# A change to a kernel

A Trainium2 kernel in raw Bass. Each change is traced through the code before it is run; then its result is given, and at the end why.

## The inputs

From the reference program:

~~~python
kernel_name = 'mk_recurrent_d1_jaxref_r2_9564ea'
_drawn_inputs = setup_inputs
def setup_inputs(seed: int=0):
    np.random.seed(seed)
    _w = jnp.asarray
    def _L0_attn_setup():
        import jax, jax.numpy as jnp
        import numpy as np
        D_MODEL = 1024
        N_HEADS = 16
        HEAD_DIM = D_MODEL // N_HEADS
        SCALE = HEAD_DIM ** (-0.5)
        key = jax.random.key(seed)
        ks = jax.random.split(key, 9)
        B, L, D = (4, 2048, D_MODEL)
        s = 1.0 / np.sqrt(D)
        inp = {'x': jax.random.normal(ks[0], (B, L, D), dtype=jnp.float32)}
        inp['Wq'] = jax.random.normal(ks[1], (D, D), dtype=jnp.float32) * s
        inp['bq'] = jnp.zeros((D,), dtype=jnp.float32)
        inp['Wk'] = jax.random.normal(ks[2], (D, D), dtype=jnp.float32) * s
        inp['bk'] = jnp.zeros((D,), dtype=jnp.float32)
        inp['Wv'] = jax.random.normal(ks[3], (D, D), dtype=jnp.float32) * s
        inp['bv'] = jnp.zeros((D,), dtype=jnp.float32)
        inp['Wo'] = jax.random.normal(ks[4], (D, D), dtype=jnp.float32) * s
        inp['bo'] = jnp.zeros((D,), dtype=jnp.float32)
        return inp
    _L0_attn_in = _L0_attn_setup()
    def _L0_ffn_setup():
        import jax, jax.numpy as jnp
        import numpy as np
        E = 8
        K = 2
        CAP = 256
        H = 1024
        F = 4096
        key = jax.random.key(seed)
        ks = jax.random.split(key, 6)
        inp = {'hidden_states': jax.random.normal(ks[0], (2, 512, H), jnp.float32), 'router_w': jax.random.normal(ks[1], (E, H), jnp.float32) * (0.01 / np.sqrt(H)), 'w1': jax.random.normal(ks[2], (F, H), jnp.float32) * (1.0 / np.sqrt(H)), 'b1': jax.random.normal(ks[3], (F,), jnp.float32) * 0.01, 'w2': jax.random.normal(ks[4], (H, F), jnp.float32) * (1.0 / np.sqrt(F)), 'b2': jax.random.normal(ks[5], (H,), jnp.float32) * 0.01}
        return inp
    _L0_ffn_in = _L0_ffn_setup()
    _d = {'L0_attn_x': _L0_attn_in['x'], 'L0_attn_Wq': _L0_attn_in['Wq'], 'L0_attn_bq': _L0_attn_in['bq'], 'L0_attn_Wk': _L0_attn_in['Wk'], 'L0_attn_bk': _L0_attn_in['bk'], 'L0_attn_Wv': _L0_attn_in['Wv'], 'L0_attn_bv': _L0_attn_in['bv'], 'L0_attn_Wo': _L0_attn_in['Wo'], 'L0_attn_bo': _L0_attn_in['bo'], 'L0_ffn_router_w': _L0_ffn_in['router_w'], 'L0_ffn_w1': _L0_ffn_in['w1'], 'L0_ffn_b1': _L0_ffn_in['b1'], 'L0_ffn_w2': _L0_ffn_in['w2'], 'L0_ffn_b2': _L0_ffn_in['b2']}
    _x0 = _d['L0_attn_x']
    _d['L0_attn_x'] = jax.random.normal(jax.random.fold_in(jax.random.key(seed), 1), (4, 1024, 1024), dtype=_x0.dtype)
    del _x0
    return _d
def setup_inputs(seed=0):
    import zlib
    import numpy as np
    out = dict(_drawn_inputs(seed))
    spreads = {'L0_attn_bq': (0.0, 0.432),
     'L0_attn_bk': (0.0, 0.333),
     'L0_attn_bv': (0.0, 0.1),
     'L0_attn_bo': (0.0, 2.0)}
    factors = {'L0_ffn_b1': 8.0, 'L0_ffn_b2': 8.0}
    for name, (base, spread) in spreads.items():
        noise = np.random.default_rng([zlib.crc32(name.encode()), seed]).standard_normal(out[name].shape)
        drawn = base * np.exp(spread * noise) if base else spread * noise
        out[name] = jnp.asarray(drawn.astype(out[name].dtype))
    for name, factor in factors.items():
        out[name] = (out[name] * factor).astype(out[name].dtype)
    return out
~~~

## The kernel

This version passes the check below. Parts that the changes do not touch are left out, as marked.

~~~python
from contextlib import ExitStack
import numpy as np
import concourse.bass as bass
from concourse import mybir
F32 = mybir.dt.float32
F16 = mybir.dt.float16
I32 = mybir.dt.int32
U32 = mybir.dt.uint32
ALU = mybir.AluOpType
ACT = mybir.ActivationFunctionType
AX = mybir.AxisListType
ds = bass.ds
P = 128
TOKENS, D, F = 4096, 1024, 4096
SEQ = 1024
EXPERTS, TOPK, CAPACITY = 8, 2, 256
# ... lines 17 to 19 left out
TILES = TOKENS // P
TOKEN_BLOCKS = TOKENS // 512
SEQ_TILES = SEQ // P
CH = D // P
SLOTS = EXPERTS * CAPACITY
SLOT_TILES = SLOTS // P
BLOCK = 512
# ... lines 27 to 39 left out
HI, LO = 0, 1
# ... lines 41 to 62 left out
def apart(eng):
    eng.nop(nofuse=True)
def build(nc, x, x_t, w_kv, router, w_up, w_down, b_k, b_v, b_q, b_o, b_1, b_2, out):
    kvs_dram = nc.dram_tensor("kvs_dram", (CH, P, WIDE), F32, kind="Internal").ap()
# ... lines 67 to 75 left out
    win_dram = kvs_dram.rearrange("c p s -> p c s")
    with ExitStack() as ctx:
# ... lines 78 to 91 left out
        kv_hl = part(9, 1).bitcast(F16).rearrange("p (h e) -> p h e", h=2)
        window = [part(10 + u, 1).rearrange("p (c s) -> p c s", c=CH) for u in range(2)]
# ... lines 94 to 98 left out
        spare = sb("spare", [P, BLOCK], F32)
# ... lines 100 to 152 left out
        def table(at, name_dims, **dims):
            n = int(np.prod(list(dims.values())))
            at += 1024 * CH
            return xnT_f[:, at:at + n].rearrange(name_dims, **dims)
        N4 = TOPK * EXPERTS * TILES
        by_choice = dict(k=TOPK, e=EXPERTS, t=TILES)
        totals = table(0, "p (k e t) -> p k e t", **by_choice)
        running = table(N4, "p (k e t) -> p k e t", **by_choice)
        place = table(2 * N4, "p (k e t) -> p k e t", **by_choice)
        run_mask = table(3 * N4, "p (a t) -> p a t", a=TOPK * EXPERTS, t=TILES)
        top_v = table(4 * N4, "p (t e) -> p t e", t=TILES, e=EXPERTS)
        top_i = table(4 * N4 + 256, "p (t e) -> p t e", t=TILES, e=EXPERTS).bitcast(U32)
        chosen = xnT_f[:, 1024 * CH + 4 * N4 + 512:1024 * CH + 4 * N4 + 768].bitcast(F16)\
            .rearrange("p (k e t) -> p k e t", **by_choice)
        sums_x = table(4 * N4 + 768, "p (t e) -> p t e", t=TILES, e=EXPERTS + 1)
        iota_i = xnT_f[:, 1024 * CH + 4 * N4 + 1100:1024 * CH + 4 * N4 + 1100 + P].bitcast(I32)
        ones_f = xnT_f[:, 1024 * CH + 4 * N4 + 1300:1024 * CH + 4 * N4 + 1300 + P]
        top_f = table(4 * N4 + 1500, "p (k t) -> p k t", k=TOPK, t=TILES)
        by_expert = [xnT_f[:, 12288 + BLOCK * u:12288 + BLOCK * (u + 1)] for u in range(2)]
        ident_f = xnT_f[:, 13312:13312 + EXPERTS + 1]
        xt_in = [part(2 + 4 * u, 4).rearrange("p (c t) -> p c t", c=CH) for u in range(2)]
        EARLY, SOON = TOKEN_BLOCKS - 2, TOKEN_BLOCKS + 1
        kv_stage = ([xnT_f[:, 1024 * c:1024 * (c + 1)] for c in range(EARLY)]
                    + [xnT_f[:, 13824 + 1024 * c:13824 + 1024 * (c + 1)] for c in range(SOON - EARLY)]
# ... lines 177 to 179 left out
        before = xnT_f[:, 13568:13568 + P // 2].bitcast(F16)
# ... lines 181 to 183 left out
        upto = [spare[:, P * 3 + P // 2 * u:P * 3 + P // 2 * (u + 1)].bitcast(F16) for u in range(2)]
        rw_f = sb("rw_f", [P, CH, EXPERTS + 1], F32)
        rw_sum = sb("rw_sum", [P, EXPERTS], F32)
        routing = sb("routing", [P, 2 * TILES * EXPERTS + 2 * TOPK * TILES], F32)
        logits = routing[:, 0:TILES * EXPERTS].rearrange("p (t e) -> p t e", e=EXPERTS)
        small = routing[:, TILES * EXPERTS:2 * TILES * EXPERTS].rearrange("p (n t) -> p n t", t=TILES)
        keep, prob = (routing[:, 2 * TILES * EXPERTS + u * TOPK * TILES:2 * TILES * EXPERTS + (u + 1) * TOPK * TILES]
                      .rearrange("p (k t) -> p k t", k=TOPK) for u in range(2))
        kvq.append(routing[:, 0:BLOCK].rearrange("p (r s) -> p r s", r=2))
        bq_c = sb("bq_c", [P, CH], F32)
# ... lines 194 to 199 stand in the diff
        act_scratch = sb("act_scratch", [P, 1], F16)
# ... lines 201 to 210 left out
        loops_i = sb("loops_i", [P, 2], I32)
# ... lines 212 to 218 left out
        zeros_ready, sums_w_done = sem("zeros_ready"), sem("sums_w_done")
        const_ready = sem("const_ready")
        router_loaded, biases_loaded = sem("router_loaded"), sem("biases_loaded")
# ... lines 222 to 224 left out
        scores_done, scores_read, logits_done = sem("scores_done"), sem("scores_read"), sem("logits_done")
        logits_read = sem("logits_read")
        wkv_loaded = [sem(f"wkv_loaded{q}") for q in range(WL)]
        wkv_hi, wkv_ready = sem("wkv_hi"), sem("wkv_ready")
# ... lines 229 to 232 left out
        tables_ready, meta_ready, select_ready = sem("tables_ready"), sem("meta_ready"), sem("select_ready")
# ... lines 234 to 239 left out
        kx_ready, kxhi_ready, kxlo_ready = sem("kx_ready"), sem("kxhi_ready"), sem("kxlo_ready")
        stage_done, stage_dve, stage_act = sem("stage_done"), sem("stage_dve"), sem("stage_act")
        proj_done, proj_read = sem("proj_done"), sem("proj_read")
        kexp_ready, phik_ready = sem("kexp_ready"), sem("phik_ready")
        kv_ready, kvhi_ready, kvlo_ready = sem("kv_ready"), sem("kvhi_ready"), sem("kvlo_ready")
        win_ready, win_stored = sem("win_ready"), sem("win_stored")
        tail_stored = sem("tail_stored")
# ... lines 247 to 289 left out
        def slots(k, name):
            at = (k // (2 * GROUPS)) * 2 * BLOCK + (name[0] == "2") * BLOCK
# ... lines 292 to 329 left out
        def scores(u):
            return bank[2][0:EXPERTS + 1, u * BLOCK:(u + 1) * BLOCK]
        def by_token(u):
            n = (BLOCK // P) * (EXPERTS + 1)
            return bank[0][:, u * BLOCK:u * BLOCK + n].rearrange("p (t e) -> p t e", e=EXPERTS + 1)
# ... lines 335 to 341 stand in the diff
            copy(xT[u][:, s // 2, c, :], both[:, :, 0, :])
# ... lines 343 to 349 stand in the diff
                c = slice(CH // 2 * half, CH // 2 * (half + 1))
                sp.dma_start(xt_in[b % 2][:, c, :], x_t[b][:, c, :]).then_inc((xt_late if half else xt_loaded)[b % 2], 16)
            def load_wkv(q):
                if q >= WL:
                    sp.wait_ge(wkv_ready, q - WL + 1)
# ... lines 355 to 363 left out
            for b, weights in ((2, (1, 2)), (3, (3, 4)), (4, (5, 6)), (5, (7, 8)), (6, (9, 10, 11)), (7, (12, 13, 14, 15))):
                for half in range(2):
                    load_xt(b, half)
                    for q in weights[half::2] if b < TOKEN_BLOCKS - 1 else weights * half:
                        load_wkv(q)
            sp.wait_ge(wkv_ready, SOON + 1)
            sp.dma_start(bk_row, b_k.to_broadcast((P, D))).then_inc(rows_loaded, 16)
            sp.wait_ge(wkv_ready, SOON + 2)
# ... lines 372 to 380 stand in the diff
                apart(sp)
                sp.dma_start(x_in[u], x_tiles[(t + 2) % TILES]).then_inc(kx_loaded[u], 16)
                at = sp.value_load(start_i[0:1, ds(t, 1)], min_val=0, max_val=SLOTS)
                sp.wait_ge(win_ready, t + 2)
                sp.wait_ge(win_stored, 16 * t + 32)
                sp.wait_ge(tail_stored, 16 * tails + 16)
                apart(sp)
                sp.dma_start(win_dram[:, :, ds(at, P)], window[u]).then_inc(win_stored, 16)
            for t in range(2):
                tile(t, t)
            with sp.Fori(1, pairs) as g:
# ... lines 392 to 425 left out
            def load_row(src):
                sp.dma_start(b_row, src.to_broadcast((P, D))).then_inc(row_loaded, 16)
# ... lines 428 to 438 left out
            sp.wait_ge(proj_done, 8 * pairs)
            for a in range(US - 1):
                load_up_op(a)
            sp.wait_ge(stage_act, 4 * pairs + 2)
            sp.wait_ge(stage_dve, 6 * pairs + 2)
# ... lines 444 to 449 left out
            at = sp.value_load(start_i[0:1, ds(last, 1)], min_val=0, max_val=SLOTS)
            sp.wait_ge(win_ready, last + 2)
            sp.wait_ge(win_stored, 16 * last + 32)
            apart(sp)
            sp.dma_start(win_dram[:, :, ds(at, P)], window[0]).then_inc(sums_stored, 16)
# ... lines 455 to 544 left out
        def _(pool):
            ch = Chain(pool, pool_consts)
            ch.step(nc.gpsimd.memset(rw_f[:, :, EXPERTS:EXPERTS + 1], 1.0))
# ... lines 548 to 570 left out
                                    compare_op=ALU.not_equal, fill=-1.0, base=0, channel_multiplier=1)
            for u in range(2):
# ... lines 573 to 580 stand in the diff
                kind, n, c = UNITS[u]
                src = w_up[n] if kind == "up" else w_down[n].rearrange("p (b c) n -> p b (c n)", b=4)
# ... lines 583 to 588 left out
            def up_unit(u):
                w11, w12, w22, w21 = (unit_at(u)[:, b, :] for b in range(4))
                pool.wait_ge(sum_loaded[u % 3], 16 * (u // 3 + 1))
                nc.gpsimd.tensor_tensor(w21, w11, w21, ALU.subtract).then_inc(sum_made, 1)
                pool.wait_ge(sum_made, 4 * u + 1)
                nc.gpsimd.tensor_tensor(w22, w22, w21, ALU.subtract).then_inc(sum_made, 1)
                pool.wait_ge(sum_made, 4 * u + 2)
                nc.gpsimd.tensor_tensor(w11, w22, w11, ALU.add).then_inc(sum_made, 1)
                nc.gpsimd.tensor_tensor(w12, w12, w22, ALU.subtract).then_inc(sum_made, 1)
            def down_unit(u):
                w11, w12, w22, w21 = (unit_at(u)[:, b, :] for b in range(4))
                pool.wait_ge(sum_loaded[u % 3], 16 * (u // 3 + 1))
                nc.gpsimd.tensor_tensor(w12, w22, w12, ALU.subtract).then_inc(sum_made, 1)
# ... lines 602 to 604 left out
                nc.gpsimd.tensor_tensor(w22, w22, w11, ALU.subtract).then_inc(sum_made, 1)
                nc.gpsimd.tensor_tensor(w21, w21, w11, ALU.subtract).then_inc(sum_made, 1)
# ... lines 607 to 615 left out
            pool.wait_ge(kvlo_ready, 6)
# ... lines 617 to 635 left out
            for i, n in enumerate((0, 1, 2, 3, 4, 5, 6, 8)):
                if n > FFN_GROUPS - 1:
                    save_s(FFN_GROUPS - 1, FIRST_SUMS + LAST_SUMS)
                for p in range(8):
                    pool.wait_ge(down_done, 28 * n + 4 * min(p, 6) + 4)
                    if p < 4:
                        t = 4 * i + p
                        pool.indirect_dma_start(
                            meta_dram, bass.IndirectOffsetOnAxis(ap=slot_i[:, t:t + 1].bitcast(U32), axis=0),
                            meta[:, t, :], None, bounds_check=SLOTS - 1, oob_is_err=False).then_inc(meta_stored, 16)
# ... lines 646 to 680 left out
            for i in range(PAIRS):
# ... lines 682 to 687 stand in the diff
            def copy(dst, src):
                return nc.scalar.activation(dst, src, ACT.Copy)
            for b, weights in enumerate(WKV_BEHIND):
                act.wait_ge(scores_done, b + 1)
                if b >= 2:
                    act.wait_ge(logits_done, b - 1)
                nc.scalar.activation(by_expert[b % 2][0:EXPERTS + 1, :], scores(b % 2), ACT.Copy).then_inc(scores_read, 1)
                if b == TOKEN_BLOCKS - 2:
# ... lines 696 to 698 left out
                for q in weights:
                    high_wkv(q)
                if b == TOKEN_BLOCKS - 2:
                    for h in (HI, LO):
# ... lines 703 to 724 stand in the diff
                    at = nc.s_assert_within(kept + n * P, 0, SLOTS)
                    for h in (HI, LO):
# ... lines 727 to 733 stand in the diff
                    e = slice(half * BLOCK, (half + 1) * BLOCK)
                    nc.scalar.activation(k_exp[:, e], k_raw[:, e], ACT.Exp)
# ... lines 736 to 743 stand in the diff
                    if s == 0 and not first:
                        exp_k(1)
                if first:
                    exp_k(0)
                    exp_k(1)
                    zero_columns()
                def high_x():
                    act.wait_ge(kx_ready, t + 3)
                    nc.scalar.activation(x_hl[u][:, HI, :], x_in[u], ACT.Copy, scale=XS).then_inc(kxhi_ready, 1)
                if not first:
                    high_x()
                for half in range(2):
                    act.wait_ge(kv_ready, 2 + 2 * t + half + 1)
                    if first:
                        act.wait_ge(tail_stored, 16 * tails + 16)
                    e = slice(half * BLOCK, (half + 1) * BLOCK)
# ... lines 760 to 767 stand in the diff
            act.wait_ge(biases_loaded, 32)
# ... lines 769 to 863 left out
            def gate_weights():
                act.wait_ge(scaled, 1)
                nc.scalar.activation(logits[:, :, :], logits[:, :, :], ACT.Exp)
                nc.scalar.activation(prob[:, :, :], prob[:, :, :], ACT.Exp).then_inc(probs_ready, 1)
# ... lines 868 to 985 left out
        def _(dve):
# ... lines 987 to 996 stand in the diff
            nc.vector.tensor_copy(ident_f, ident[:, 0:EXPERTS + 1]).then_inc(zeros_ready, 1)
            own = Chain(dve, dve_route)
            dve.wait_ge(sums_w_done, 1)
            own.link(nc.vector.tensor_scalar(rw_sum[:, :], bank[3][:, 0:EXPERTS], -1.0 / D, None, ALU.mult))
            def stats_x(u, n, loaded):
# ... lines 1002 to 1006 left out
                apart(dve)
# ... lines 1008 to 1010 left out
                apart(dve)
                nc.vector.tensor_scalar(v, mv[u][:, 1:2], EPS, None, ALU.add).then_inc(root_step, 1)
                dve.wait_ge(root_step, 8 * n - 7)
                apart(dve)
# ... lines 1015 to 1017 left out
                for i in range(3):
                    dve.wait_ge(root_step, 8 * n - 5 + 2 * i)
                    apart(dve)
                    nc.vector.scalar_tensor_tensor(a, y, h, y, ALU.mult, ALU.mult).then_inc(root_step, 1)
                    dve.wait_ge(root_step, 8 * n - 4 + 2 * i)
                    apart(dve)
# ... lines 1024 to 1026 left out
            def norm_x(u, col, n):
                dve.wait_ge(rstd_ready, n)
                nc.vector.tensor_copy(rstd_t[:, ds(col, 1)], rstd[u][:, :])
                nc.vector.tensor_scalar(x_in[u], x_in[u], mv[u][:, 0:1], rstd[u][:, :],
                                        ALU.subtract, ALU.mult).then_inc(kx_ready, 1)
            def low_x(u, n):
                dve.wait_ge(kxhi_ready, n)
                nc.vector.scalar_tensor_tensor(x_hl[u][:, LO, :], x_in[u], XS, x_hl[u][:, HI, :],
                                               ALU.mult, ALU.subtract).then_inc(kxlo_ready, 1)
            def low_wkv(q):
                dve.wait_ge(wkv_hi, q + 1)
                nc.vector.scalar_tensor_tensor(wkv[:, q, LO, :], kv_stage[q], WS, wkv[:, q, HI, :],
                                               ALU.mult, ALU.subtract).then_inc(wkv_ready, 1)
            for b, weights in enumerate(WKV_BEHIND):
# ... lines 1041 to 1046 left out
                nc.vector.tensor_tensor(logits[:, tb, :], sums_x[:, tb, EXPERTS:EXPERTS + 1].to_broadcast(whole),
                                        rw_sum[:, :].unsqueeze(1).to_broadcast(whole), ALU.mult).then_inc(logits_read, 1)
                dve.wait_ge(logits_read, b + 3)
                own.link(nc.vector.tensor_tensor(logits[:, tb, :], logits[:, tb, :], sums_x[:, tb, 0:EXPERTS], ALU.add))
                for t in range(tb.start, tb.stop):
                    ins = nc.vector.max(top_v[:, t, :], logits[:, t, :])
                own.link(ins)
                for t in range(tb.start, tb.stop):
                    ins = nc.vector.max_index(top_i[:, t, :], top_v[:, t, :], logits[:, t, :])
                own.link(ins)
                own.link(nc.vector.tensor_copy(top_f[:, :, tb].rearrange("p k t -> p t k"), top_i[:, tb, 0:TOPK]))
                for k in range(TOPK):
                    ins = nc.vector.tensor_tensor(
                        chosen[:, k, :, tb], top_f[:, k, tb].unsqueeze(1).to_broadcast((P, EXPERTS, BLOCK // P)),
                        iota[:, 0:EXPERTS].unsqueeze(2).to_broadcast((P, EXPERTS, BLOCK // P)), ALU.is_equal)
                ins.then_inc(chosen_ready, 1)
                if b == TOKEN_BLOCKS - 2:
                    low_x(1, 2)
                for q in weights:
                    low_wkv(q)
# ... lines 1067 to 1077 left out
            own.link(nc.vector.tensor_tensor(flat4(place), flat4(running), flat4(totals), ALU.subtract))
            own.link(nc.vector.tensor_tensor(flat4(place), flat4(place), out_bank(4), ALU.add))
            for e in range(EXPERTS):
# ... lines 1081 to 1086 left out
                                             AX.X, ALU.add))
# ... lines 1088 to 1098 stand in the diff
            own.link(nc.vector.tensor_copy(rank[:, 0:TILES], out_bank(6)[:, 0:TILES]))
            own.link(nc.vector.scalar_tensor_tensor(rank_kept[:, 0:TILES], rank[:, 0:TILES], 1.0, kept,
                                                    ALU.add, ALU.mult))
            own.link(nc.vector.tensor_scalar(rank_kept[:, 0:TILES], rank_kept[:, 0:TILES], -1.0, None, ALU.add))
# ... lines 1103 to 1111 stand in the diff
            own.link(nc.vector.tensor_reduce(loops_f[:, 0:1], last_tile, AX.X, ALU.max))
            nc.vector.memset(start_i[:, 0:1], 0)
# ... lines 1114 to 1116 left out
                                             ALU.mult, ALU.is_lt))
            own.link(nc.vector.tensor_reduce(loops_f[:, 0:1], count[:, 0:TILES // 2], AX.X, ALU.add))
# ... lines 1119 to 1126 stand in the diff
            own.link(nc.vector.tensor_scalar(count[:, 0:SLOT_TILES + 1], iota[:, 0:SLOT_TILES + 1], float(P),
                                             loops_f[:, 1:2], ALU.mult, ALU.is_le))
            own.link(nc.vector.tensor_reduce(loops_f[:, 1:2], count[:, 0:SLOT_TILES + 1], AX.X, ALU.add))
            nc.vector.tensor_copy(loops_i[:, 1:2], loops_f[:, 1:2]).then_inc(tables_ready, 1)
            own.link(nc.vector.tensor_tensor(start, start, rank[:, 0:TILES], ALU.add))
            own.link(nc.vector.scalar_tensor_tensor(start, start, -float(NO_ROW), kept, ALU.add, ALU.mult))
            own.link(nc.vector.tensor_scalar(start, start, float(NO_ROW), None, ALU.add))
# ... lines 1134 to 1140 stand in the diff
                dve.wait_ge(win_ready, t + 1)
                w = window[u]
                for c in range(2):
                    ins = nc.vector.scalar_tensor_tensor(
                        w[:, 4 * c:4 * c + 4, :],
                        bank[2 + u][:, c * BLOCK:(c + 1) * BLOCK].rearrange("p (c s) -> p c s", c=4), 1.0 / KVS,
                        carry[:, 4 * c:4 * c + 4].unsqueeze(2).to_broadcast((P, 4, P)), ALU.mult, ALU.add)
                ins.then_inc(stage_dve, 1)
                dve.wait_ge(stage_dve, 3 * t + 3)
                nc.vector.tensor_scalar(carry[:, :], w[:, :, P - 1], go_on[:, ds(t, 1)], None, ALU.mult)\
                  .then_inc(win_ready, 1)
            def tile(t, u, g, first=False, second=False):
                e = [slice(h * BLOCK, (h + 1) * BLOCK) for h in range(2)]
                def read_k(half):
                    dve.wait_ge(proj_done, 4 * t + half + 1)
                    nc.vector.scalar_tensor_tensor(k_raw[:, e[half]], out_bank(half), INV_XW, bk_row[:, e[half]],
                                                   ALU.mult, ALU.add).then_inc(proj_read, 1)
# ... lines 1158 to 1167 stand in the diff
                def prepare():
                    norm_x(u, t + 2, t + 3)
                    kept_columns(u, t + 2)
                def places():
                    nc.vector.tensor_scalar(upto[u][:, :], iota[:, :], rank[:, ds(t, 1)], None, ALU.is_ge)
                def phi_k():
                    for half in range(2):
                        dve.wait_ge(kexp_ready, 2 * t + half + 1)
                        ins = nc.vector.scalar_tensor_tensor(k_exp[:, e[half]], k_exp[:, e[half]], 1.0,
                                                             k_raw[:, e[half]], ALU.min, ALU.add)
# ... lines 1178 to 1185 stand in the diff
                    if not second:
                        stats_x(u, t + 3, 16 * g + 32)
                    read_k(1)
                    if second:
                        stats_x(u, t + 3, 16 * g + 32)
                    else:
                        read_odd(1)
# ... lines 1193 to 1195 left out
                    if not second:
                        low_x(u, t + 3)
                        read_odd(3)
                for half in range(2):
                    dve.wait_ge(proj_done, 4 * t + 2 + half + 1)
# ... lines 1201 to 1206 left out
                    nc.vector.tensor_tensor(v_raw[:, e[half]], v_raw[:, e[half]], k_exp[:, e[half]], ALU.mult)\
                      .then_inc(kv_ready, 1)
                for half in range(2):
                    dve.wait_ge(kvhi_ready, 2 * t + half + 1)
                    ins = nc.vector.scalar_tensor_tensor(kv_hl[:, LO, e[half]], v_raw[:, e[half]], KVS,
                                                         kv_hl[:, HI, e[half]], ALU.mult, ALU.subtract)
                    ins.then_inc(kvlo_ready, 1)
                if first:
                    stats_x(u, t + 3, 16 * g + 32)
                    prepare()
                if second:
# ... lines 1218 to 1223 stand in the diff
            def low_x_sum(i):
                half, s, c, b = 1 - i // 16, i % 16 // 8, i % 8 // 2, i % 2
                dve.wait_ge(xsum_hi, X_ORDER.index(i) + 1)
                to = x_sum(half, s, b)
                nc.vector.scalar_tensor_tensor(to[:, LO, c, :], out_bank(2 * c + b), 1.0, to[:, HI, c, :],
                                               ALU.mult, ALU.subtract).then_inc(xsum_lo, 1)
            last = 2 * pairs
            for i in X_ORDER[:6]:
                low_x_sum(i)
            sums(0, last, 10 * pairs + 4)
            nc.vector.memset(scratch[31], 0.0).then_inc(sums_done, 1)
            def low_up(k, j):
                a = split_up(k, j)
                dve.wait_ge(up_hi, a + 1)
                nc.vector.scalar_tensor_tensor(up_ring(j)[:, LO, :], up_stage[a % US], WM, up_ring(j)[:, HI, :],
                                               ALU.mult, ALU.subtract).then_inc(up_w[j], 16)
            def low_down(n, j):
                d = 7 * n + j
                dve.wait_ge(down_hi, d + 1)
                nc.vector.scalar_tensor_tensor(down_ring[:, j, :, LO, :], down_stage[d % DS].rearrange("p (c n) -> p c n", c=2),
                                               WM, down_ring[:, j, :, HI, :], ALU.mult, ALU.subtract).then_inc(down_w[j], 16)
            nc.vector.tensor_tensor(prob[:, :, :], prob[:, :, :],
                                    rstd_t[:, 0:TILES].unsqueeze(1).to_broadcast((P, TOPK, TILES)), ALU.mult)
            nc.vector.tensor_tensor(logits[:, :, :], logits[:, :, :],
                                    rstd_t[:, 0:TILES].unsqueeze(2).to_broadcast((P, TILES, EXPERTS)), ALU.mult)\
              .then_inc(scaled, 1)
            def gate_weights():
                own = Chain(dve, dve_weights)
                dve.wait_ge(probs_ready, 1)
                own.link(nc.vector.tensor_reduce(z[:, :], logits[:, :, :], AX.X, ALU.add))
                own.link(nc.vector.reciprocal(z[:, :], z[:, :]))
                own.link(nc.vector.tensor_tensor(prob[:, :, :], prob[:, :, :], keep[:, :, :], ALU.mult))
                own.link(nc.vector.tensor_tensor(prob[:, 0, :], prob[:, 0, :], prob[:, 1, :], ALU.add))
                nc.vector.tensor_tensor(meta[:, :, 1].bitcast(F32), prob[:, 0, :], z[:, :], ALU.mult).then_inc(meta_ready, 1)
# ... lines 1258 to 1303 left out
            def s3(k):
                value_ready(k, "21")
                nc.vector.tensor_tensor(g_block("S3"), g_block("11"), g_block("21"), ALU.subtract).then_inc(g_sum, 1)
            def s2(k):
                dve.wait_ge(g_sum, 4 * k + 1)
                nc.vector.tensor_tensor(g_block("S2"), g_block("22"), g_block("S3"), ALU.subtract).then_inc(g_sum, 1)
            def s4(k):
                dve.wait_ge(g_sum, 4 * k + 2)
                dve.wait_ge(g_lo, made_count(k, "12"))
                nc.vector.tensor_tensor(g_block("S4"), g_block("12"), g_block("S2"), ALU.subtract).then_inc(g_sum, 1)
# ... lines 1314 to 1316 left out
            def low_g(k, name):
                dve.wait_ge(g_hi, made_count(k, name))
                to = g_ops[:, A_NAMES.index(name), k % 2, :, :]
                nc.vector.scalar_tensor_tensor(to[:, LO, :], g_block(name), CS if is_attention(k // 2) else HS,
                                               to[:, HI, :], ALU.mult, ALU.subtract).then_inc(g_lo, 1)
# ... lines 1322 to 1348 left out
            def result(half, i, part=None):
# ... lines 1350 to 1356 left out
                at = slice(0, D) if part is None else slice(part * BLOCK, (part + 1) * BLOCK)
# ... lines 1358 to 1525 left out
        def _(pe):
            mm = nc.tensor.matmul
            def scores_by_expert(u, chunks):
                for c in chunks:
                    ins = mm(scores(u), rw_f[:, c, :], xt_in[u][:, c, :], start=(c == 0), stop=(c == CH - 1))
# ... lines 1531 to 1534 left out
            def scores_by_token(u, b):
                pe.wait_ge(scores_read, b + 1)
                pe.wait_ge(logits_read, b + 1)
                for i in range(BLOCK // P):
                    ins = mm(by_token(u)[:, i, :],
                             by_expert[u][0:EXPERTS + 1, i * P:(i + 1) * P], ident_f[0:EXPERTS + 1, :],
                             start=True, stop=True)
                ins.then_inc(logits_done, 1)
            def block_scores(u, b, loaded):
                pe.wait_ge(xt_loaded[u], 16 * loaded)
                scores_by_expert(u, range(CH // 4))
                scores_by_token(1 - u, b - 1)
# ... lines 1547 to 1565 stand in the diff
                    second_half(u, g + 2 - u, range(CH // 2, CH)).then_inc(scores_done, 1)
            block_scores(1, TOKEN_BLOCKS - 1, TOKEN_BLOCKS // 2)
            second_half(1, TOKEN_BLOCKS // 2, range(CH // 2, CH - 2))
            pe.wait_ge(const_ready, 1)
            for h in (HI, LO):
                pe.wait_ge(kxlo_ready if h else kxhi_ready, 1)
                for c in range(CH):
                    ins = mm(TRANSPOSED[h][:, c * P:(c + 1) * P], x_hl[0][:, h, c * P:(c + 1) * P], ident[:, :],
# ... lines 1574 to 1580 stand in the diff
                    for i, (a, b) in enumerate(PASSES):
                        ins = mm(out_bank(n), xT[u][:, a, c, :], wkv[:, (n // 2) * CH + c, b, e],
                                 start=(c == 0 and i == 0), stop=(c == CH - 1 and i == 2), skip_group_check=True)
                return ins
# ... lines 1585 to 1591 stand in the diff
            mm(out_bank(4), before[:, :], picks, start=True, stop=True)
# ... lines 1593 to 1604 stand in the diff
                    ins = mm(bank[pair][:, c * 2 * P:(c + 1) * 2 * P], x_hl[u][:, s // 2, cc * P:(cc + 1) * P],
                             select[u][:, :, :].rearrange("p w t -> p (w t)"), start=True, stop=True)
                ins.then_inc(stage_done, 1)
            pe.wait_ge(select_ready, 1)
            for h in (HI, LO):
# ... lines 1610 to 1616 stand in the diff
            def sum_kv(u, par, n):
                for c in range(CH):
                    for h in (HI, LO):
                        ins = mm(bank[2 + u][:, c * P:(c + 1) * P], kv_hl[:, h, c * P:(c + 1) * P], upto[par][:, :],
                                 start=(h == HI), stop=(h == LO))
# ... lines 1622 to 1640 stand in the diff
                project(u, t, 0)
                pe.wait_ge(kvlo_ready, 2 * t + 2)
                sum_kv(u, 1 - u, 5 * t + 4)
                pe.wait_ge(kxlo_ready, t + 2)
                for s in range(4):
                    if s == 1:
                        project(u, t, 1)
                        pe.wait_ge(stage_dve, 3 * t + 3)
                    if s == 2:
                        pe.wait_ge(stage_act, 2 * t + 3)
                    if s == 3:
                        project(u, t, 2)
                        pe.wait_ge(stage_dve, 3 * t + 4)
                    select_x(1 - u, s, 2 + (u + 1 + s) % 2)
                project(u, t, 3)
            pe.wait_ge(stage_act, 4)
            pe.wait_ge(stage_dve, 5)
            project(1, 1, 0)
            project(1, 1, 1)
            pe.wait_ge(kvlo_ready, 4)
            sum_kv(1, 0, 9)
            project(1, 1, 2)
            pe.wait_ge(kxlo_ready, 3)
            select_x(0, 0, 2)
            pe.wait_ge(stage_dve, 6)
            select_x(0, 1, 3)
            pe.wait_ge(proj_read, 8)
            project_chunks(1, 3, range(CH // 2))
            pe.wait_ge(stage_act, 5)
            select_x(0, 2, 2)
# ... lines 1671 to 1677 stand in the diff
                    tile(2 * g + u, u)
            def x_sum_product(i):
# ... lines 1680 to 1684 left out
                for m, (name, plus) in enumerate(terms):
                    cc, at = (0 if name[0] == "1" else 4) + c, 2 * BLOCK * half + (BLOCK if name[1] == "2" else 0)
                    for h in (HI, LO):
                        ins = mm(out_bank(2 * c + b), (ident if plus else nident)[:, :], xnT[:, h, cc, at:at + BLOCK],
                                 start=(s == 0 and m == 0 and h == HI),
                                 stop=(m == len(terms) - 1 and h == LO), skip_group_check=True)
                ins.then_inc(xsum_done, 1)
            pe.wait_ge(stage_dve, 6 * pairs + 2)
            pe.wait_ge(stage_act, 4 * pairs + 2)
            for i in range(4):
                pe.wait_ge(proj_read, 8 * pairs + (2, 2, 3, 4)[i])
# ... lines 1696 to 1698 left out
            pe.wait_ge(kvlo_ready, 4 * pairs + 2)
            sum_kv(0, 1, 10 * pairs + 4)
# ... lines 1701 to 1704 left out
            def product(k, j, out_to, first):
# ... lines 1706 to 1836 left out
~~~

## The check

Each version is built for the chip and then run in the instruction-level simulator with its race detector on. The run must end, and the outputs must be finite and agree with the reference within bounds. A version can fail by a data race, a semaphore race, a deadlock, NaN or inf, wrong values, a read of memory that it has not written, or a refusal by the build. The simulator fills memory that was never written with NaN and refuses most reads of bytes that still belong to an earlier tile. The race detector takes semaphore waits and drains, with what follows from them, as order. Queue order serves between TensorE's matmuls and transposes, except in the row-tile case below; on another engine it does not order a compute instruction's write after an earlier compute instruction's read, whatever the distance. It also counts as data races, when nothing orders them, two engines on one PSUM bank and 32-partition quadrant, reads included; two matmuls from different row tiles of one tiling mode into one bank and quadrant; and two Pool instructions in which different Q7 cores both read or both write the same 16 partitions, the cores being counted from each operand's start partition. A wait on an engine's compute instruction covers its earlier compute instructions. Most reads of SBUF or PSUM bytes last written under another tensor's name are refused, padding included.

## Change 1, to the kernel above

~~~diff
--- before.py
+++ after.py
@@ -194,6 +194,7 @@
         b1_c = sb("b1_c", [P, F // P], F32)
         zero_c = sb("zero_c", [P, 1], F16)
         nothing = part(16, 1)[:, 0:BLOCK // 2]
+        rw_in = table(0, "p (c e) -> p c e", c=CH, e=EXPERTS)
         rw_chunks = table(N4, "p (e o) -> p e o", e=EXPERTS, o=1)
         bn = [sb(f"bn{u}", [P, 2, 6], F32) for u in range(2)]
         mv = [sb(f"mv{u}", [P, 2], F32) for u in range(2)]
@@ -335,7 +336,8 @@
         TRANSPOSED, KEPT = (bank[1], bank[3]), (bank[2], bank[3])
         def all_chunks(pair):
             return pair[:, :].rearrange("p (c t) -> p c t", c=CH)
-        WKV_BEHIND = ((), (), (0,), (1, 2), (3, 4), (5, 6, 7, 8), (9, 10, 11), (12, 13, 14, 15))
+        WKV_BEHIND = ((), (), (0,), (1, 2), (3, 4), (5, 6, 7, 8), (9, 10, 11), (12, 13))
+        WKV_LAST = (14, 15)
         def read_selected(copy, u, s, pair, at, signal):
             c = slice(4 * (s % 2), 4 * (s % 2) + 4)
             both = bank[pair][:, :].rearrange("p (c w t) -> p c w t", c=4, w=2)
@@ -343,7 +345,6 @@
             copy(xnT[:, s // 2, c, at], both[:, :, 1, :]).then_inc(signal, 1)
         @block.sync
         def _(sp):
-            sp.dma_start(rw_f[:, :, 0:EXPERTS], router).then_inc(router_loaded, 16)
             def load_xt(b, half):
                 if b >= 2:
                     sp.wait_ge(scores_done if half else xt_half, b - 1)
@@ -372,9 +373,9 @@
             sp.dma_start(bv_row, b_v.to_broadcast((P, D))).then_inc(v_row_loaded, 16)
             sp.dma_start(bq_c[:, :], b_q).then_inc(biases_loaded, 16)
             sp.dma_start(b1_c[:, :], b_1).then_inc(biases_loaded, 16)
-            sp.wait_ge(tables_ready, 1)
+            sp.wait_ge(tables_ready, 2)
             pairs = sp.value_load(loops_i[0:1, 0:1], min_val=2, max_val=TILES // 2)
-            sp.wait_ge(tables_ready, 2)
+            sp.wait_ge(tables_ready, 3)
             tails = sp.value_load(loops_i[0:1, 1:2], min_val=1, max_val=SLOT_TILES + 1)
             def tile(t, u):
                 sp.wait_ge(kxlo_ready, t + 1)
@@ -573,8 +574,12 @@
                 last = nc.gpsimd.tensor_copy(select[u][:, 0, :], ident[:, :])
             last.then_inc(const_ready, 1)
             pool.dma_start(meta_dram.rearrange("(p t) c -> p t c", p=P), meta_s[:, :, :]).then_inc(meta_filled, 16)
+            pool.wait_ge(scores_done, TOKEN_BLOCKS)
+            nc.gpsimd.memset(kv_hl[:, :, :], 0.0).then_inc(kvlo_ready, 2)
+            pool.wait_ge(wkv_ready, 12)
+            nc.gpsimd.memset(window[0], 0.0).then_inc(win_ready, 1)
             pool.wait_ge(wkv_ready, 2 * CH)
-            pool.wait_ge(tables_ready, 1)
+            pool.wait_ge(tables_ready, 2)
             def unit_at(u):
                 return late_sums if u >= len(UNITS) - LATE_UNITS else sum_ring[u % 3]
             def load_unit(u):
@@ -682,6 +687,7 @@
                 pool.wait_ge(fin_stored[i], 64)
         @block.scalar
         def _(act):
+            act.dma_start(rw_in, router).then_inc(router_loaded, 16)
             def high_wkv(q):
                 act.wait_ge(wkv_loaded[q % WL], 16 * (q // WL + 1))
                 nc.scalar.activation(wkv[:, q, HI, :], kv_stage[q], ACT.Copy, scale=WS).then_inc(wkv_hi, 1)
@@ -703,22 +709,28 @@
                         act.wait_ge(stage_done, h + 1)
                         ins = copy(xT[0][:, h, :, :], all_chunks(TRANSPOSED[h]))
                     ins.then_inc(stage_act, 1)
+            for q in WKV_LAST:
+                high_wkv(q)
+            act.wait_ge(wkv_ready, SOON)
             act.wait_ge(tables_ready, 1)
-            act.wait_ge(wkv_ready, SOON)
             for h in (HI, LO):
                 act.wait_ge(stage_done, 3 + h)
                 ins = copy(xnT[:, h, :, 0:P], all_chunks(KEPT[h]))
             ins.then_inc(stage_act, 1)
-            pairs = act.value_load(loops_i[0:1, 0:1], min_val=2, max_val=TILES // 2)
             act.wait_ge(tables_ready, 2)
+            at = act.value_load(start_i[0:1, 2:3], min_val=0, max_val=SLOTS)
+            act.wait_ge(stage_done, 6)
+            apart(act)
+            read_selected(copy, 1, 0, 3, ds(at, P), stage_act)
+            act.wait_ge(tables_ready, 3)
             kept = act.value_load(start_i[0:1, TILES + 1:TILES + 2], min_val=0, max_val=SLOTS)
             tails = act.value_load(loops_i[0:1, 1:2], min_val=1, max_val=SLOT_TILES + 1)
             act.wait_ge(kvlo_ready, 2)
             zeros = kv_hl[:, :, :].rearrange("p h e -> p (h e)").bitcast(F32).rearrange("p (c s) -> p c s", c=CH)
             with act.Fori(0, tails) as n:
-                at = nc.s_assert_within(kept + n * P, 0, SLOTS)
+                at_n = nc.s_assert_within(kept + n * P, 0, SLOTS)
                 apart(act)
-                act.dma_start(win_dram[:, :, ds(at, P)], zeros).then_inc(tail_stored, 16)
+                act.dma_start(win_dram[:, :, ds(at_n, P)], zeros).then_inc(tail_stored, 16)
             def zero_columns():
                 act.wait_ge(stage_dve, 5)
                 with act.Fori(0, tails) as n:
@@ -727,7 +739,7 @@
                         copy(xnT[:, h, :, ds(at, P)], zero_c[:, :].unsqueeze(2).to_broadcast((P, CH, P)))
                 copy(act_scratch[:, :], zero_c[:, :]).then_inc(x_filled, 1)
                 act.wait_ge(x_filled, 1)
-            def tile(t, u, first=False, second=False):
+            def tile(t, u, start=None, first=False, second=False):
                 def exp_k(half):
                     act.wait_ge(proj_read, 4 + 4 * t + half + 1)
                     act.wait_ge(kv_ready, 2 * t + half + 1)
@@ -736,8 +748,13 @@
                     nc.scalar.activation(k_raw[:, e], k_raw[:, e], ACT.Relu).then_inc(kexp_ready, 1)
                 if not first:
                     exp_k(0)
-                at = act.value_load(start_i[0:1, ds(t + 2, 1)], min_val=0, max_val=SLOTS)
-                for s in range(4) if second else (0, 2):
+                if first:
+                    act.wait_ge(stage_done, 8)
+                    apart(act)
+                    read_selected(copy, 1, 2, 3, ds(start, P), stage_act)
+                else:
+                    at = act.value_load(start_i[0:1, ds(t + 2, 1)], min_val=0, max_val=SLOTS)
+                for s in () if first else range(4) if second else (0, 2):
                     act.wait_ge(stage_done, 5 * t + 4 + 1 + s + 1)
                     apart(act)
                     read_selected(copy, 1 - u, s, 2 + (u + 1 + s) % 2, ds(at, P), stage_dve if s % 2 else stage_act)
@@ -760,8 +777,9 @@
                     nc.scalar.activation(kv_hl[:, HI, e], v_raw[:, e], ACT.Copy, scale=KVS).then_inc(kvhi_ready, 1)
                 if first:
                     high_x()
-            tile(0, 0, first=True)
+            tile(0, 0, at, first=True)
             tile(1, 1, second=True)
+            pairs = act.value_load(loops_i[0:1, 0:1], min_val=2, max_val=TILES // 2)
             with act.Fori(1, pairs) as g:
                 for u in range(2):
                     tile(2 * g + u, u)
@@ -987,10 +1005,11 @@
             nc.vector.memset(nothing, 0.0).then_inc(zeros_ready, 1)
             scratch = [small[:, 0, n:n + 1] for n in range(TILES)]
             for i, (s, n) in enumerate(((logits_read, 2), (proj_read, 4), (win_stored, 32), (tail_stored, 16),
-                         (kv_ready, 2), (stage_dve, 2))):
+                         (kv_ready, 2), (stage_dve, 3))):
                 nc.vector.memset(scratch[i], 0.0).then_inc(s, n)
             dve.wait_ge(router_loaded, 16)
-            nc.vector.tensor_reduce(rw_chunks[:, :, :], rw_f[:, :, 0:EXPERTS].rearrange("p c e -> p e c"),
+            nc.vector.tensor_copy(rw_f[:, :, 0:EXPERTS], rw_in).then_inc(zeros_ready, 1)
+            nc.vector.tensor_reduce(rw_chunks[:, :, :], rw_in.rearrange("p c e -> p e c"),
                                     AX.X, ALU.add).then_inc(zeros_ready, 1)
             dve.wait_ge(const_ready, 1)
             nc.vector.tensor_copy(iota[:, :], iota_i)
@@ -1088,11 +1107,8 @@
             kept = small[:, 1, :]
             own.link(nc.vector.tensor_tensor(kept, keep[:, 0, :], keep[:, 1, :], ALU.max))
             nc.vector.tensor_copy(kept_h[:, :], kept).then_inc(kept_ready, 1)
-            nc.vector.memset(kv_hl[:, :, :], 0.0).then_inc(kvlo_ready, 2)
-            for k in range(TOPK):
-                nc.vector.tensor_tensor(prob[:, k, :], top_v[:, :, k], top_v[:, :, 0], ALU.subtract)
-            nc.vector.tensor_tensor(logits[:, :, :], logits[:, :, :],
-                                    top_v[:, :, 0:1].to_broadcast((P, TILES, EXPERTS)), ALU.subtract)
+            for q in WKV_LAST:
+                low_wkv(q)
             dve.wait_ge(ranks_ready, 1)
             tile_kept, run_kept, start = small[:, 2, :], small[:, 3, :], small[:, 4, :]
             nc.vector.tensor_copy(tile_kept, out_bank(7)[:, 0:TILES])
@@ -1103,9 +1119,14 @@
             def kept_columns(u, col):
                 return nc.vector.tensor_scalar(select[u][:, 1, :], iota[:, :], rank_kept[:, ds(col, 1)], None,
                                                ALU.is_equal)
-            kept_columns(0, 0).then_inc(select_ready, 1)
+            for u in range(2):
+                kept_columns(u, u).then_inc(select_ready, 1)
             last_tile, count = small[:, 5, :], small[:, 6, :]
             nc.vector.tensor_tensor_scan(run_kept, run_mask[:, 0, :], tile_kept, 0.0, ALU.mult, ALU.add)
+            for k in range(TOPK):
+                nc.vector.tensor_tensor(prob[:, k, :], top_v[:, :, k], top_v[:, :, 0], ALU.subtract)
+            nc.vector.tensor_tensor(logits[:, :, :], logits[:, :, :],
+                                    top_v[:, :, 0:1].to_broadcast((P, TILES, EXPERTS)), ALU.subtract).then_inc(tables_ready, 1)
             own.link(nc.vector.scalar_tensor_tensor(last_tile, tile_kept, 0.0, iota[:, 1:TILES + 1],
                                                     ALU.is_gt, ALU.mult))
             nc.vector.tensor_tensor(start, run_kept, tile_kept, ALU.subtract)
@@ -1119,8 +1140,6 @@
             own.link(nc.vector.tensor_scalar(loops_f[:, 0:1], loops_f[:, 0:1], 2.0, None, ALU.max))
             nc.vector.tensor_copy(loops_i[:, 0:1], loops_f[:, 0:1])
             nc.vector.memset(carry[:, :], 0.0).then_inc(win_ready, 1)
-            nc.vector.memset(upto[1][:, :], 0.0)
-            kept_columns(1, 1)
             nc.vector.memset(scratch[30], 0.0).then_inc(tables_ready, 1)
             own.link(nc.vector.tensor_scalar(loops_f[:, 1:2], run_kept[:, TILES - 1:TILES], -1.0, float(SLOTS),
                                              ALU.mult, ALU.add))
@@ -1134,7 +1153,6 @@
             nc.vector.tensor_copy(slot_i[:, :], start)
             dve.wait_ge(wkv_ready, 2 * CH)
             dve.wait_ge(rows_loaded, 16)
-            pairs = dve.value_load(loops_i[0:1, 0:1], min_val=2, max_val=TILES // 2)
             def sums(u, t, n):
                 dve.wait_ge(stage_done, n + 1)
                 dve.wait_ge(win_stored, 16 * t + 16)
@@ -1158,10 +1176,12 @@
                 def read_odd(s):
                     dve.wait_ge(stage_done, 5 * t + 4 + 1 + s + 1)
                     read_selected(nc.vector.tensor_copy, 1 - u, s, 2 + (u + 1 + s) % 2, ds(at, P), stage_dve)
-                read_k(0)
+                if not first:
+                    read_k(0)
                 if second:
                     low_x(1 - u, t + 2)
-                sums(u, t, 5 * t + 4)
+                if not first:
+                    sums(u, t, 5 * t + 4)
                 if second:
                     dve.wait_ge(x_filled, 1)
                 at = dve.value_load(start_i[0:1, ds(t + 2, 1)], min_val=0, max_val=SLOTS)
@@ -1178,8 +1198,9 @@
                         ins.then_inc(phik_ready, 1)
                 if first:
                     read_odd(1)
+                    read_k(0)
+                    read_odd(3)
                     read_k(1)
-                    read_odd(3)
                     places()
                     phi_k()
                 else:
@@ -1218,6 +1239,7 @@
                     low_x(u, t + 3)
             tile(0, 0, 0, first=True)
             tile(1, 1, 0, second=True)
+            pairs = dve.value_load(loops_i[0:1, 0:1], min_val=2, max_val=TILES // 2)
             with dve.Fori(1, pairs) as g:
                 for u in range(2):
                     tile(2 * g + u, u, g)
@@ -1547,19 +1569,19 @@
                 scores_by_expert(u, range(CH // 4, CH // 2)).then_inc(xt_half, 1)
             pe.wait_ge(zeros_ready, 1)
             zeros = nothing.bitcast(F16)
-            for _ in range(11):
+            for _ in range(8):
                 mm(out_bank(2), zeros[:, 0:P], zeros, start=True, stop=True)
-            pe.wait_ge(router_loaded, 16)
+            pe.wait_ge(zeros_ready, 2)
             pe.wait_ge(pool_consts, 1)
             pe.wait_ge(xt_first, 16)
             scores_by_expert(0, range(CH // 4))
             pe.wait_ge(xt_loaded[0], 16)
             scores_by_expert(0, range(CH // 4, CH // 2)).then_inc(xt_half, 1)
             pe.wait_ge(pool_consts, 2)
-            pe.wait_ge(zeros_ready, 2)
+            pe.wait_ge(zeros_ready, 3)
             mm(bank[3][:, 0:EXPERTS], ones_f, rw_chunks[:, :, 0], start=True, stop=True).then_inc(sums_w_done, 1)
             second_half(0, 1, range(CH // 2, CH)).then_inc(scores_done, 1)
-            pe.wait_ge(zeros_ready, 3)
+            pe.wait_ge(zeros_ready, 4)
             with pe.Fori(0, TOKEN_BLOCKS // 2 - 1) as g:
                 for u in (1, 0):
                     block_scores(u, 2 * g + 2 - u, g + 2 - u)
@@ -1574,7 +1596,6 @@
                              start=True, stop=True)
                 ins.then_inc(stage_done, 1)
             scores_by_expert(1, range(CH - 2, CH)).then_inc(scores_done, 1)
-            scores_by_token(1, TOKEN_BLOCKS - 1)
             def project_chunks(u, n, chunks):
                 e = slice((n % 2) * BLOCK, (n % 2 + 1) * BLOCK)
                 for c in chunks:
@@ -1585,7 +1606,9 @@
             pe.wait_ge(stage_act, 1)
             pe.wait_ge(wkv_ready, CH)
             pe.wait_ge(logits_read, TOKEN_BLOCKS + 1)
-            project_chunks(0, 0, range(CH)).then_inc(proj_done, 1)
+            project_chunks(0, 0, range(1))
+            scores_by_token(1, TOKEN_BLOCKS - 1)
+            project_chunks(0, 0, range(1, CH)).then_inc(proj_done, 1)
             pe.wait_ge(chosen_ready, TOKEN_BLOCKS)
             picks = chosen[:, :, :, :].rearrange("p k e t -> p (k e t)")
             pe.wait_ge(scores_read, TOKEN_BLOCKS)
@@ -1593,12 +1616,15 @@
             mm(out_bank(5), ones[:, :], picks, start=True, stop=True).then_inc(places_ready, 1)
             pe.wait_ge(logits_read, TOKEN_BLOCKS + 2)
             project_chunks(0, 1, range(CH)).then_inc(proj_done, 1)
-            pe.wait_ge(wkv_ready, 2 * CH)
+            pe.wait_ge(wkv_ready, CH + CH // 2)
             project_chunks(0, 2, range(CH // 2))
             pe.wait_ge(kept_ready, 1)
             mm(out_bank(6)[:, 0:TILES], before[:, :], kept_h[:, :], start=True, stop=True)
             mm(out_bank(7)[:, 0:TILES], ones[:, :], kept_h[:, :], start=True, stop=True).then_inc(ranks_ready, 1)
-            project_chunks(0, 2, range(CH // 2, CH)).then_inc(proj_done, 1)
+            pe.wait_ge(wkv_ready, WKV_LAST[0])
+            project_chunks(0, 2, range(CH // 2, CH - 2))
+            pe.wait_ge(wkv_ready, 2 * CH)
+            project_chunks(0, 2, range(CH - 2, CH)).then_inc(proj_done, 1)
             def select_x(u, s, pair):
                 for c in range(4):
                     cc = 4 * (s % 2) + c
@@ -1610,7 +1636,7 @@
                 for c in range(CH):
                     ins = mm(KEPT[h][:, c * P:(c + 1) * P], x_hl[0][:, h, c * P:(c + 1) * P], select[0][:, 1, :],
                              start=True, stop=True)
-                ins.then_inc(stage_done, 1)
+                ins.then_inc(stage_done, 2 if h == LO else 1)
             def project(u, t, n):
                 pe.wait_ge(proj_read, 4 * t + n + 1)
                 project_chunks(u, n, range(CH)).then_inc(proj_done, 1)
@@ -1622,19 +1648,17 @@
                 ins.then_inc(stage_done, 1)
             project_chunks(0, 3, range(0, 3))
             pe.wait_ge(stage_act, 2)
-            pe.wait_ge(kvlo_ready, 2)
-            sum_kv(0, 1, 4)
+            pe.wait_ge(select_ready, 2)
             pe.wait_ge(kxlo_ready, 2)
             select_x(1, 0, 3)
+            select_x(1, 1, 2)
             project_chunks(0, 3, range(3, 5))
-            pe.wait_ge(stage_dve, 3)
-            select_x(1, 1, 2)
-            project_chunks(0, 3, range(5, 7))
             pe.wait_ge(stage_act, 3)
             select_x(1, 2, 3)
+            project_chunks(0, 3, range(5, 6))
             pe.wait_ge(stage_dve, 4)
             select_x(1, 3, 2)
-            project_chunks(0, 3, range(7, CH)).then_inc(proj_done, 1)
+            project_chunks(0, 3, range(6, CH)).then_inc(proj_done, 1)
             def tile(t, u):
                 pe.wait_ge(stage_act, 2 * t + 2)
                 pe.wait_ge(stage_dve, 3 * t + 2)
@@ -1671,7 +1695,7 @@
             pe.wait_ge(stage_dve, 7)
             select_x(0, 3, 3)
             project_chunks(1, 3, range(CH // 2, CH)).then_inc(proj_done, 1)
-            pe.wait_ge(tables_ready, 1)
+            pe.wait_ge(tables_ready, 2)
             pairs = pe.value_load(loops_i[0:1, 0:1], min_val=2, max_val=TILES // 2)
             with pe.Fori(1, pairs) as g:
                 for u in range(2):
~~~

### Trace

1. Hunks in order.
- `rw_in`: a new 64-column view at `table(0)` of `xnT_f`, on the bytes of `totals`. `router` now arrives there from the scalar queue, and DVE copies it into `rw_f`.
- `WKV_BEHIND` gives up weights 14 and 15, which move to `WKV_LAST` on ACT and DVE.
- `tables_ready` gains a first step, so its waits on sp, pool and pe become 2 and 3, and those on act are 1, 2 and 3.
- The zeroing of `kv_hl` (`kvlo_ready` +2) and of `window[0]` (`win_ready` +1) moves to Pool.
- ACT reads selection s=0 early.
- `stage_dve` is preset to 3. `sums(0, 0, 4)` and `sum_kv(0, 1, 4)` are dropped. KEPT LO increments `stage_done` by 2.
- `kept_columns(1, 1)` moves earlier, and the memset of `upto[1]` goes.
- DVE reads are reordered in tile 0, and the `pairs` loads move.
- PE has 8 warm-up products, `zeros_ready` counts 1 to 4, `scores_by_token(1, 7)` after one chunk, and finer `wkv_ready` waits.

2. `rw_in`. Could other data sit there? It covers columns 8192 to 8255. The printed stages cover 0 to 6143 and 13824 upward, and `rw_chunks` starts at 8192+512, so none collides. The DMA is first on the ACT queue and DVE waits `router_loaded` 16. `zeros_ready` runs: `nothing` 1, the copy 2, the reduce 3, `ident_f` 4. PE waits 2 before using `rw_f`, with `pool_consts` 1 for the ninth column, and 3 before `rw_chunks`. The copy writes 8 of 9 columns and Pool's memset the ninth, so their bytes are disjoint. The later reuse as `totals` follows PE's waits on `zeros_ready`, then `scores_done`, then logits, so the write after read is ordered by semaphores.

3. `tables_ready`. DVE makes every increment: the logits subtraction gives 1, `scratch[30]` gives 2, the tails copy gives 3. The old 1 and 2 become 2 and 3 at the printed waits, except ACT's wait for 1 before the KEPT copies, which stays at 1. ACT's wait for 1 guards KEPT copies into `xnT`, which overwrite table bytes. Are any tables still read afterwards? `top_v` is last read by the `prob` and `logits` subtractions, and `run_mask` by the scan before them; all end by value 1. `chosen` and `by_expert` were read by PE before `places_ready` and `logits_done`, which DVE has passed.

4. PE order. `project_chunks(0, 0, range(1))` needs `stage_act` 1, `wkv_ready` 8 and `logits_read` 9. Can these depend on block 7's token scores, which PE issues only afterwards? `logits_read` is preset to 2, so 9 means blocks 0 to 6, whose products are issued. `wkv_ready` reaches 9 at b=5. `stage_act` 1 comes from ACT b=6, after transposes already issued. `scores_read` 8 needs `scores_done` 8, already signalled, and `logits_done` 6. No cycle. `out_bank(0)` and `by_token(1)` are different 2 KiB halves of `bank[0]`, so the open accumulation in one is not disturbed by the other's start flag.

5. Weights. For n=2, c uses weight 8+c. `wkv_ready` 12 covers c 0 to 3, 14 covers c 4 and 5, and 16 covers c 6 and 7. After `kept_ready`, DVE runs `low_wkv(14)`, needing `wkv_hi` 15; ACT issues it right after its loop, before waiting on tables. PE's `ranks_ready` products need only `kept_ready`. This drains without a loop.

6. `stage_done`. Transposes give 1 and 2, KEPT gives 3 and then 5, and `select_x` gives 6, 7, 8, 9. ACT waits 4 for KEPT LO, met by 5; then 6 and 8. DVE waits 7 and 9. `sum_kv(1, 0, 9)` makes 10, which `sums(1, …, 9)` waits for. The one skipped value, 4, is awaited, and 5 meets it.

7. Banks. `select_x(1,0,3)` and `select_x(1,1,2)` follow `stage_act` 2, after both KEPT reads. Does the removed `stage_dve` 3 wait expose bank 2? Its reader, `sums(0)`, is gone. `select_x(1,2,3)` waits `stage_act` 3 (ACT's s=0 read), and `select_x(1,3,2)` waits `stage_dve` 4 (preset 3 plus `read_odd(1)`). The second `read_odd` makes 5, as `zero_columns` and PE expect. `sums(1)` makes 6, matching `3 * t + 3`.

8. `win_ready`. Pool and DVE each add one. Could a wait be met by either? The only printed wait for 1 was in `sums(0)`, now skipped. The first wait is 2 in sp `tile(0)` and in `sums(1)`, which needs both; 3 comes only after `sums(1)`. Window 0 should be zero with zero carry, since the old product used zeroed `kv_hl` and `upto[1]`, so values match. `win_stored` stays preset to 32; `sums` at t=2 waits 48, the first store of `window[0]`.

9. Pool memsets. `kv_hl` is part 9, the tail of `xt_in[1]` (parts 6 to 9). `scores_done` 8 follows the last product from it. The ACT tail DMA waits `kvlo_ready` 2, and HI writes wait `tail_stored`. DVE's LO increments follow `kvhi_ready`, so no other increment can meet the 2. `window[0]` is part 10; which stage shares it is in lines left out. The wait at 12 covers stages 0 to 11, consistent with `bk_row` and `bv_row` replacing stages after 10 and 11, but not provable here.

10. ACT's early read. `start_i[2]` is read after `tables_ready` 2; its writer is among left-out lines, after the printed memset of `start_i` and apparently before `scratch[30]`. Column 2 is what old tile 0 used (t+2). The selected write can overlap KEPT columns 0 to 127. PE waited `stage_act` 2 before `select_x`, and ACT waits `stage_done` 6, so the two writes are ordered; DVE's write has the same chain through 7. `xT[1]` reuse comes after all 16 weights, since value 1 now follows `low_wkv(15)`.

11. `select[1]` and `upto[1]`. Both `kept_columns` follow linked `rank_kept`, and PE waits `select_ready` 2 before `select_x(1,0,3)`. `upto[1]` is first read as par 1 in tile 2, after `places()` of tile 1 and `kvlo_ready` 6.

12. Tile 0 on DVE: `read_odd(1)`, `read_k(0)`, `read_odd(3)`, `read_k(1)`. `read_k(0)` needs `proj_done` 1, long met. `read_odd(3)` needs `select_x(1,3,2)`, which needs ACT's s=0 read and `read_odd(1)`; neither needs `proj_read`. ACT's `exp_k(0)` comes after its s=2 read. `pairs` is loaded before each loop that uses it, and renaming to `at_n` keeps `at` intact.

13. Weighing: most counts and reuses close on printed lines. The riskiest new access is Pool's early memset of `window[0]`, guarded by `pool.wait_ge(wkv_ready, 12)` before it and by the `win_ready` 2 wait after it; the unseen layout and `start_i` writer leave some doubt. The forecast is a pass.

Verdict before the run: it passes the check (chance of passing: 80 in 100).

### Result

The version passed the check. It also gave the right result on a Trainium2 chip.

## Why change 1 passed

A near version failed with a data race:

~~~text
RaceCondition: Single-core race (core 0)
READ(spare) without proper synchronization with prior op WRITE(spare) which is DVE instruction #207, but this READ is only synchronized with DVE instructions through #195.
Prior Instruction I-6603 : DVE TensorScalarPtr out=[dt.float16@spare_set+640:[[1024, 128], [1, 128]]] in=[dt.float32@spare_set:[[512, 128], [1, 128]], dt.float32@rank_kept_set+1:[[34, 128], [1, 1]]] op0=AluOpType.is_equal reverse0=False op1=AluOpType.bypass reverse1=False apply_transpose=False is_tensor_scalar_addr=False is_scalar_tensor_tensor=False is_tensor_tensor_scan=False negate_second_output=False 
[cut]
~~~

From that version to this one:

~~~diff
--- before.py
+++ after.py
@@ -1120,5 +1120,6 @@
                 return nc.vector.tensor_scalar(select[u][:, 1, :], iota[:, :], rank_kept[:, ds(col, 1)], None,
                                                ALU.is_equal)
-            kept_columns(0, 0).then_inc(select_ready, 1)
+            for u in range(2):
+                kept_columns(u, u).then_inc(select_ready, 1)
             last_tile, count = small[:, 5, :], small[:, 6, :]
             nc.vector.tensor_tensor_scan(run_kept, run_mask[:, 0, :], tile_kept, 0.0, ALU.mult, ALU.add)
@@ -1140,5 +1141,4 @@
             nc.vector.tensor_copy(loops_i[:, 0:1], loops_f[:, 0:1])
             nc.vector.memset(carry[:, :], 0.0).then_inc(win_ready, 1)
-            kept_columns(1, 1)
             nc.vector.memset(scratch[30], 0.0).then_inc(tables_ready, 1)
             own.link(nc.vector.tensor_scalar(loops_f[:, 1:2], run_kept[:, TILES - 1:TILES], -1.0, float(SLOTS),
@@ -1649,4 +1649,5 @@
             project_chunks(0, 3, range(0, 3))
             pe.wait_ge(stage_act, 2)
+            pe.wait_ge(select_ready, 2)
             pe.wait_ge(kxlo_ready, 2)
             select_x(1, 0, 3)
~~~

The weak point is the second selection operand. `select_x(1, 0, 3)` on PE reads `select[1][:, 1, :]`, which `kept_columns(1, 1)` writes on DVE. In the kernel before the change, that write stood before the memset of `scratch[30]`, whose `tables_ready` step ACT awaited before its KEPT copies. PE's `stage_act` 2 therefore covered it. The change puts a new first `tables_ready` step on the `logits` subtraction, so `stage_act` 2 no longer reaches as far as `scratch[30]`.

What now orders the pair is `kept_columns(u, u).then_inc(select_ready, 1)` for both u, placed early, and `pe.wait_ge(select_ready, 2)` before the product. The early place alone would also order it: both writes now stand before the `logits` subtraction, so `tables_ready` 1 and with it `stage_act` 2 cover them again. The `select_ready` wait is a second, direct order.

The near version had only `kept_columns(0, 0)` signalled and left `kept_columns(1, 1)` after the `carry` memset. Its message names the prior write: an `is_equal` TensorScalarPtr into `spare_set` with scalar `rank_kept_set+1`, column 1, so `kept_columns(1, 1)`. That write is DVE instruction #207, while the reader was synchronized only through #195. The reader is cut off; it is likely the first `select_x(1, 0, 3)` matmul. The deciding rule comes from the message and the stated check: a read on another engine needs a wait that covers the write. The Trainium overview agrees that engines synchronize only through semaphores.

The trace in hindsight. The forecast was right. Step 11 decided it: it pairs both `kept_columns` with PE's `select_ready` 2, the very order that the near version lacked. It did not say why the old place of `kept_columns(1, 1)` no longer served, namely that the new first `tables_ready` step weakened `stage_act` 2, and step 13 ranked the `window[0]` memset as riskier. Steps 9 and 10 left open which stage shares part 10 and who writes `start_i` column 2, both in left-out lines; the pass shows that neither caused a race or a wrong value in the run. Step 4's separate halves of `bank[0]` also lean on the unprinted `out_bank`.

To carry over. When a semaphore gains an earlier step and a waiter moves to it, list every write that the old step covered indirectly for third engines, and check that each still has a wait before its reader.
